# Start-up and first two steps re-scheduled across all queues: gathers, first shift banks, low parts, scratch stores

A Trainium2 kernel in raw Bass, reviewed for correctness before it was run.

## The reference

~~~python
import numpy as np
import jax
import jax.numpy as jnp
def _softmax(x, axis=-1):
    return jax.nn.softmax(x, axis=axis)
def _gelu(x):
    return jax.nn.gelu(x, approximate=True)
def _silu(x):
    return jax.nn.silu(x)
def _sigmoid(x):
    return jax.nn.sigmoid(x)
def _layernorm(x, axis=-1, eps=1e-05):
    m = jnp.mean(x, axis=axis, keepdims=True)
    v = jnp.var(x, axis=axis, keepdims=True)
    return (x - m) / jnp.sqrt(v + eps)
def _scatter_add(tgt, idx, src, axis=0):
    return tgt.at[idx].add(src)
def _segment_sum(src, seg, n):
    return jax.ops.segment_sum(src, seg, n)
kernel_name = 'mk_dlrm_tower_d1_rec_r8_dcca1a'
def setup_inputs(seed: int=0):
    np.random.seed(seed)
    _w = jnp.asarray
    def _rec_inputs():
        import jax
        import jax.numpy as jnp
        _tk = jax.random.key(seed)
        dense_ctx = jax.random.normal(jax.random.fold_in(_tk, 190), (1024, 16), jnp.float32)
        ids = jnp.stack([jax.random.randint(jax.random.fold_in(_tk, 200 + f), (1024,), 0, v, jnp.int32) for f, v in enumerate([12500, 1250, 12500, 125000, 12500, 1250, 1250, 1000, 1000, 1250, 12500, 12500, 125000, 125000, 1250, 12500, 12500, 125000, 1250, 1000, 1000, 125000, 125000, 125000, 125000, 1000, 12500, 125000, 12500, 1250, 125000, 1000])], axis=1)
        tbl_0 = 0.05 * jax.random.normal(jax.random.fold_in(_tk, 500 + 0), (12500, 16), jnp.float32)
        tbl_1 = 0.05 * jax.random.normal(jax.random.fold_in(_tk, 500 + 1), (1250, 16), jnp.float32)
        tbl_2 = 0.05 * jax.random.normal(jax.random.fold_in(_tk, 500 + 2), (12500, 16), jnp.float32)
        tbl_3 = 0.05 * jax.random.normal(jax.random.fold_in(_tk, 500 + 3), (125000, 16), jnp.float32)
        tbl_4 = 0.05 * jax.random.normal(jax.random.fold_in(_tk, 500 + 4), (12500, 16), jnp.float32)
        tbl_5 = 0.05 * jax.random.normal(jax.random.fold_in(_tk, 500 + 5), (1250, 16), jnp.float32)
        tbl_6 = 0.05 * jax.random.normal(jax.random.fold_in(_tk, 500 + 6), (1250, 16), jnp.float32)
        tbl_7 = 0.05 * jax.random.normal(jax.random.fold_in(_tk, 500 + 7), (1000, 16), jnp.float32)
        tbl_8 = 0.05 * jax.random.normal(jax.random.fold_in(_tk, 500 + 8), (1000, 16), jnp.float32)
        tbl_9 = 0.05 * jax.random.normal(jax.random.fold_in(_tk, 500 + 9), (1250, 16), jnp.float32)
        tbl_10 = 0.05 * jax.random.normal(jax.random.fold_in(_tk, 500 + 10), (12500, 16), jnp.float32)
        tbl_11 = 0.05 * jax.random.normal(jax.random.fold_in(_tk, 500 + 11), (12500, 16), jnp.float32)
        tbl_12 = 0.05 * jax.random.normal(jax.random.fold_in(_tk, 500 + 12), (125000, 16), jnp.float32)
        tbl_13 = 0.05 * jax.random.normal(jax.random.fold_in(_tk, 500 + 13), (125000, 16), jnp.float32)
        tbl_14 = 0.05 * jax.random.normal(jax.random.fold_in(_tk, 500 + 14), (1250, 16), jnp.float32)
        tbl_15 = 0.05 * jax.random.normal(jax.random.fold_in(_tk, 500 + 15), (12500, 16), jnp.float32)
        tbl_16 = 0.05 * jax.random.normal(jax.random.fold_in(_tk, 500 + 16), (12500, 16), jnp.float32)
        tbl_17 = 0.05 * jax.random.normal(jax.random.fold_in(_tk, 500 + 17), (125000, 16), jnp.float32)
        tbl_18 = 0.05 * jax.random.normal(jax.random.fold_in(_tk, 500 + 18), (1250, 16), jnp.float32)
        tbl_19 = 0.05 * jax.random.normal(jax.random.fold_in(_tk, 500 + 19), (1000, 16), jnp.float32)
        tbl_20 = 0.05 * jax.random.normal(jax.random.fold_in(_tk, 500 + 20), (1000, 16), jnp.float32)
        tbl_21 = 0.05 * jax.random.normal(jax.random.fold_in(_tk, 500 + 21), (125000, 16), jnp.float32)
        tbl_22 = 0.05 * jax.random.normal(jax.random.fold_in(_tk, 500 + 22), (125000, 16), jnp.float32)
        tbl_23 = 0.05 * jax.random.normal(jax.random.fold_in(_tk, 500 + 23), (125000, 16), jnp.float32)
        tbl_24 = 0.05 * jax.random.normal(jax.random.fold_in(_tk, 500 + 24), (125000, 16), jnp.float32)
        tbl_25 = 0.05 * jax.random.normal(jax.random.fold_in(_tk, 500 + 25), (1000, 16), jnp.float32)
        tbl_26 = 0.05 * jax.random.normal(jax.random.fold_in(_tk, 500 + 26), (12500, 16), jnp.float32)
        tbl_27 = 0.05 * jax.random.normal(jax.random.fold_in(_tk, 500 + 27), (125000, 16), jnp.float32)
        tbl_28 = 0.05 * jax.random.normal(jax.random.fold_in(_tk, 500 + 28), (12500, 16), jnp.float32)
        tbl_29 = 0.05 * jax.random.normal(jax.random.fold_in(_tk, 500 + 29), (1250, 16), jnp.float32)
        tbl_30 = 0.05 * jax.random.normal(jax.random.fold_in(_tk, 500 + 30), (125000, 16), jnp.float32)
        tbl_31 = 0.05 * jax.random.normal(jax.random.fold_in(_tk, 500 + 31), (1000, 16), jnp.float32)
        _rk = jax.random.fold_in(_tk, 7)
        W_top1 = 0.0693375 * jax.random.normal(jax.random.fold_in(_tk, 801), (208, 512), jnp.float32)
        W_top2 = 0.0441942 * jax.random.normal(jax.random.fold_in(_tk, 802), (512, 256), jnp.float32)
        W_top3 = 0.0625 * jax.random.normal(jax.random.fold_in(_tk, 803), (256, 1), jnp.float32)
        b_top1 = jnp.zeros((512,), jnp.float32)
        b_top2 = jnp.zeros((256,), jnp.float32)
        return (dense_ctx, ids, tbl_0, tbl_1, tbl_2, tbl_3, tbl_4, tbl_5, tbl_6, tbl_7, tbl_8, tbl_9, tbl_10, tbl_11, tbl_12, tbl_13, tbl_14, tbl_15, tbl_16, tbl_17, tbl_18, tbl_19, tbl_20, tbl_21, tbl_22, tbl_23, tbl_24, tbl_25, tbl_26, tbl_27, tbl_28, tbl_29, tbl_30, tbl_31, W_top1, b_top1, W_top2, b_top2, W_top3)
    dense_ctx, ids, tbl_0, tbl_1, tbl_2, tbl_3, tbl_4, tbl_5, tbl_6, tbl_7, tbl_8, tbl_9, tbl_10, tbl_11, tbl_12, tbl_13, tbl_14, tbl_15, tbl_16, tbl_17, tbl_18, tbl_19, tbl_20, tbl_21, tbl_22, tbl_23, tbl_24, tbl_25, tbl_26, tbl_27, tbl_28, tbl_29, tbl_30, tbl_31, W_top1, b_top1, W_top2, b_top2, W_top3 = _rec_inputs()
    def _L0_rec_setup():
        import jax, jax.numpy as jnp
        import numpy as np
        B, M, D = (2048, 32, 16)
        LAYERS = [64, 64, 64]
        key = jax.random.key(seed)
        ks = jax.random.split(key, 4)
        inp = {'embeddings': jax.random.normal(ks[0], (B, M, D), dtype=jnp.float32)}
        hk_1 = M
        for i, hk in enumerate(LAYERS):
            scale = (2.0 / (M * hk_1 + hk)) ** 0.5
            inp[f'W{i}'] = jax.random.normal(ks[i + 1], (M, hk_1, hk), dtype=jnp.float32) * scale
            hk_1 = hk
        return inp
    _L0_rec_all = _L0_rec_setup()
    _L0_rec_in = {k: v for k, v in _L0_rec_all.items() if k in ('W0', 'W1', 'W2')}
    del _L0_rec_all
    return {'dense_ctx': dense_ctx, 'ids': ids, 'tbl_0': tbl_0, 'tbl_1': tbl_1, 'tbl_2': tbl_2, 'tbl_3': tbl_3, 'tbl_4': tbl_4, 'tbl_5': tbl_5, 'tbl_6': tbl_6, 'tbl_7': tbl_7, 'tbl_8': tbl_8, 'tbl_9': tbl_9, 'tbl_10': tbl_10, 'tbl_11': tbl_11, 'tbl_12': tbl_12, 'tbl_13': tbl_13, 'tbl_14': tbl_14, 'tbl_15': tbl_15, 'tbl_16': tbl_16, 'tbl_17': tbl_17, 'tbl_18': tbl_18, 'tbl_19': tbl_19, 'tbl_20': tbl_20, 'tbl_21': tbl_21, 'tbl_22': tbl_22, 'tbl_23': tbl_23, 'tbl_24': tbl_24, 'tbl_25': tbl_25, 'tbl_26': tbl_26, 'tbl_27': tbl_27, 'tbl_28': tbl_28, 'tbl_29': tbl_29, 'tbl_30': tbl_30, 'tbl_31': tbl_31, 'W_top1': W_top1, 'b_top1': b_top1, 'W_top2': W_top2, 'b_top2': b_top2, 'W_top3': W_top3, 'L0_rec_W0': _L0_rec_in['W0'], 'L0_rec_W1': _L0_rec_in['W1'], 'L0_rec_W2': _L0_rec_in['W2']}
def reference(dense_ctx, ids, tbl_0, tbl_1, tbl_2, tbl_3, tbl_4, tbl_5, tbl_6, tbl_7, tbl_8, tbl_9, tbl_10, tbl_11, tbl_12, tbl_13, tbl_14, tbl_15, tbl_16, tbl_17, tbl_18, tbl_19, tbl_20, tbl_21, tbl_22, tbl_23, tbl_24, tbl_25, tbl_26, tbl_27, tbl_28, tbl_29, tbl_30, tbl_31, W_top1, b_top1, W_top2, b_top2, W_top3, L0_rec_W0, L0_rec_W1, L0_rec_W2):
    import jax
    import jax.numpy as jnp
    def _L0_rec_ref(embeddings, W0, W1, W2):
        import jax, jax.numpy as jnp
        import numpy as np
        B, M, D = (2048, 32, 16)
        LAYERS = [64, 64, 64]
        x0 = embeddings
        xk = x0
        outs = []
        for W in (W0, W1, W2):
            xk = jax.nn.relu(jnp.einsum('bmd,bhd,mhk->bkd', x0, xk, W))
            outs.append(jnp.sum(xk, axis=2))
        return jnp.concatenate(outs, axis=1)
    e = jnp.stack([tbl_0[ids[:, 0]], tbl_1[ids[:, 1]], tbl_2[ids[:, 2]], tbl_3[ids[:, 3]], tbl_4[ids[:, 4]], tbl_5[ids[:, 5]], tbl_6[ids[:, 6]], tbl_7[ids[:, 7]], tbl_8[ids[:, 8]], tbl_9[ids[:, 9]], tbl_10[ids[:, 10]], tbl_11[ids[:, 11]], tbl_12[ids[:, 12]], tbl_13[ids[:, 13]], tbl_14[ids[:, 14]], tbl_15[ids[:, 15]], tbl_16[ids[:, 16]], tbl_17[ids[:, 17]], tbl_18[ids[:, 18]], tbl_19[ids[:, 19]], tbl_20[ids[:, 20]], tbl_21[ids[:, 21]], tbl_22[ids[:, 22]], tbl_23[ids[:, 23]], tbl_24[ids[:, 24]], tbl_25[ids[:, 25]], tbl_26[ids[:, 26]], tbl_27[ids[:, 27]], tbl_28[ids[:, 28]], tbl_29[ids[:, 29]], tbl_30[ids[:, 30]], tbl_31[ids[:, 31]]], axis=1)
    z = _L0_rec_ref(e, L0_rec_W0, L0_rec_W1, L0_rec_W2)
    z = z.reshape(z.shape[0], -1)
    h = jnp.concatenate([z, dense_ctx], axis=1)
    h = jnp.maximum(h @ W_top1 + b_top1, 0.0)
    h = jnp.maximum(h @ W_top2 + b_top2, 0.0)
    y = h @ W_top3
    return y
_drawn_inputs = setup_inputs
def setup_inputs(seed=0):
    import zlib
    import numpy as np
    out = dict(_drawn_inputs(seed))
    spreads = {'b_top1': (0.0, 2.0), 'b_top2': (0.0, 0.8)}
    factors = {'tbl_0': 8.0,
     'tbl_1': 8.0,
     'tbl_2': 8.0,
     'tbl_3': 8.0,
     'tbl_4': 8.0,
     'tbl_5': 8.0,
     'tbl_6': 8.0,
     'tbl_7': 8.0,
     'tbl_8': 8.0,
     'tbl_9': 8.0,
     'tbl_10': 8.0,
     'tbl_11': 8.0,
     'tbl_12': 8.0,
     'tbl_13': 8.0,
     'tbl_14': 8.0,
     'tbl_15': 8.0,
     'tbl_16': 8.0,
     'tbl_17': 8.0,
     'tbl_18': 8.0,
     'tbl_19': 8.0,
     'tbl_20': 8.0,
     'tbl_21': 8.0,
     'tbl_22': 8.0,
     'tbl_23': 8.0,
     'tbl_24': 8.0,
     'tbl_25': 8.0,
     'tbl_26': 8.0,
     'tbl_27': 8.0,
     'tbl_28': 8.0,
     'tbl_29': 8.0,
     'tbl_30': 8.0,
     'tbl_31': 8.0,
     'L0_rec_W0': 3.626,
     'L0_rec_W1': 8.0,
     'L0_rec_W2': 8.0,
     'dense_ctx': 7.609}
    for name, (base, spread) in spreads.items():
        noise = np.random.default_rng([zlib.crc32(name.encode()), seed]).standard_normal(out[name].shape)
        drawn = base * np.exp(spread * noise) if base else spread * noise
        out[name] = jnp.asarray(drawn.astype(out[name].dtype))
    for name, factor in factors.items():
        out[name] = (out[name] * factor).astype(out[name].dtype)
    return out
~~~

## The kernel before

This version passed the check below.

~~~python
from contextlib import ExitStack
import concourse.bass as bass
from concourse import mybir
F32 = mybir.dt.float32
F32R = mybir.dt.float32r
I32 = mybir.dt.int32
ALU = mybir.AluOpType
ACT = mybir.ActivationFunctionType
AX_X = mybir.AxisListType.X
P = 128
BATCH = 1024
FIELDS = 32
DIM = 16
MAPS = 64
DENSE = 16
HID1, HID2 = 512, 256
ROWS = [12500, 1250, 12500, 125000, 12500, 1250, 1250, 1000, 1000, 1250, 12500, 12500, 125000, 125000, 1250,
        12500, 12500, 125000, 1250, 1000, 1000, 125000, 125000, 125000, 125000, 1000, 12500, 125000, 12500,
        1250, 125000, 1000]
COLS = BATCH * DIM
HALF = 512
PAIR = 2 * HALF
STEPS = COLS // PAIR
STEP_B = BATCH // STEPS
HALF_B = STEP_B // 2
QUART = P // FIELDS
GATHERS = STEP_B // QUART
GROUP = 2
TILES = FIELDS * MAPS // P
POOL_TILES = 3
GROUPS = -(-(TILES - POOL_TILES) // GROUP)
TWICE = 4
TWICE_GROUPS = TWICE // GROUP
GROUP_TILES = [range(GROUP * g, min(GROUP * (g + 1), TILES - POOL_TILES)) for g in range(GROUPS)]
POOL_RANGE = range(TILES - POOL_TILES, TILES)
SHIFT_TILES = 4
SHIFT_GROUPS = SHIFT_TILES // GROUP
SHIFT_RANGES = [range(GROUP * g, GROUP * (g + 1)) for g in range(SHIFT_GROUPS)]
LOW_BEFORE = 3
SHIFT_BEHIND = 5
X0_BEFORE = 2
POOL_BEFORE = 5
EARLY_GATHERS = 11
BANKS = 2 * SHIFT_TILES
RING = 4
PER_STEP = 2 * GROUPS + SHIFT_GROUPS
X0_LOADS = 16 * QUART
def first(s):
    return isinstance(s, int) and s == 0
def cin_tower_kernel(nc, table, ids, id_offset, dense_t, w0_a, w0_b, w0_sq, w1, w2, shifts,
                     wt1_a, wt1_b, bt1, wt2, bt2, wt3, x0_rows, x0_parts, out):
    with ExitStack() as ctx:
        def sb(name, shape, dt=F32):
            return ctx.enter_context(nc.sbuf_tensor(name, shape, dt))
        def bank(name):
            return ctx.enter_context(nc.psum_tensor(name, [P, HALF], F32))
        def sem(name):
            return ctx.enter_context(nc.semaphore(name))
        ids_sb = sb("ids_sb", [P, BATCH // QUART], I32)
        off_sb = sb("off_sb", [P, GATHERS], I32)
        row_sb = sb("row_sb", [P, 2, GATHERS], I32)
        emb = sb("emb", [P, 2, GATHERS * DIM])
        emb_hi = sb("emb_hi", [P, 2, GATHERS * DIM], F32R)
        emb_lo = sb("emb_lo", [P, 2, GATHERS * DIM], F32R)
        shifts_sb = sb("shifts_sb", [2 * FIELDS, SHIFT_TILES, P], F32R)
        x0hl = sb("x0hl", [2 * FIELDS, PAIR], F32R)
        w0s_sb = sb("w0s_sb", [P, SHIFT_TILES, MAPS])
        wsq_sb = sb("wsq_sb", [P, MAPS])
        w1_sb = sb("w1_sb", [P, TILES, MAPS])
        w2_sb = sb("w2_sb", [P, TILES, MAPS])
        x0x4 = sb("x0x4", [P, PAIR])
        x0sh = sb("x0sh", [P, SHIFT_TILES, PAIR])
        x0bc = sb("x0bc", [P, TILES + TWICE + POOL_TILES, PAIR])
        prod = sb("prod", [P, RING, GROUP, PAIR])
        squares = sb("squares", [P, PAIR])
        pool_prod = sb("pool_prod", [P, POOL_TILES, PAIR])
        shifts_in = pool_prod[0:2 * FIELDS, 0, 0:SHIFT_TILES * P].rearrange("p (t c) -> p t c", c=P)
        w0a_sb = pool_prod[:, 1, 0:SHIFT_TILES * MAPS].rearrange("p (t k) -> p t k", k=MAPS)
        w0b_sb = pool_prod[:, 1, SHIFT_TILES * MAPS:2 * SHIFT_TILES * MAPS].rearrange("p (t k) -> p t k", k=MAPS)
        wsq_in = pool_prod[:, 2, 0:MAPS]
        x1_sb = sb("x1_sb", [P, 2, HALF])
        x2_sb = sb("x2_sb", [P, 2, HALF])
        relu = sb("relu", [P, 3, HALF])
        z = sb("z", [P, 3, STEPS * HALF_B])
        zt_a = x0bc[:, 3, :]
        zt_b = x0bc[0:MAPS + DENSE, 0, :]
        wt1a_sb = x0bc[:, 1, 0:HID1]
        wt1b_sb = x0bc[0:MAPS + DENSE, 1, HID1:2 * HID1]
        wt2_sb = x0bc[:, 2, :].rearrange("p (k n) -> p k n", n=HID2)
        wt3_sb = sb("wt3_sb", [P, HID2 // P])
        bt1_sb = sb("bt1_sb", [P, HID1 // P])
        bt2_sb = sb("bt2_sb", [P, HID2 // P])
        h1 = x0bc[:, 5:7, :].rearrange("p a (b n) -> p (a b) n", b=2)
        h2 = x0bc[:, 7:8, :].rearrange("p a (b n) -> p (a b) n", b=2)
        y_sb = x0bc[0:1, 4, :]
        y0_ps, y1_ps, y2_ps = bank("y0_ps"), bank("y1_ps"), bank("y2_ps")
        shift_ps = bank("shift_ps")
        x1_ps = ctx.enter_context(nc.psum_tensor("x1_ps", [P, 2, HALF], F32))
        x2_ps = ctx.enter_context(nc.psum_tensor("x2_ps", [P, 2, HALF], F32))
        mlp_ps = [x1_ps[:, 0, :], x1_ps[:, 1, :], x2_ps[:, 0, :], x2_ps[:, 1, :]]
        ids_in = sem("ids_in")
        weights_in = sem("weights_in")
        mlp_in = sem("mlp_in")
        gathered = [sem(f"gathered{i}") for i in range(2)]
        scratch_out = [sem(f"scratch_out{i}") for i in range(2)]
        x0_in = sem("x0_in")
        x0hl_in = sem("x0hl_in")
        high_done = sem("high_done")
        low_done = sem("low_done")
        shifted = sem("shifted")
        shift_copied = sem("shift_copied")
        bc_in = [sem(f"bc_in{g}") for g in range(GROUPS)]
        bc_pool_in = sem("bc_pool_in")
        w0_ready = sem("w0_ready")
        products = sem("products")
        products_used = sem("products_used")
        pool_products = sem("pool_products")
        pool_products_used = sem("pool_products_used")
        x0_placed = sem("x0_placed")
        squared = sem("squared")
        squares_used = sem("squares_used")
        relu_done = [sem(f"relu{l}_done") for l in range(3)]
        spread_done = [sem(f"spread{l}_done") for l in range(2)]
        copied = [sem(f"copied{l}") for l in range(2)]
        summed = [sem(f"summed{l}") for l in range(3)]
        zt_ready = sem("zt_ready")
        mlp_mm = sem("mlp_mm")
        mlp_act = sem("mlp_act")
        stored = sem("stored")
        def layer0_end(s):
            return SHIFT_GROUPS if first(s) else s * PER_STEP - (GROUPS - SHIFT_GROUPS)
        def layer1_end(s):
            return PER_STEP * s + SHIFT_GROUPS + GROUPS
        def layer2_end(s, last=False):
            return PER_STEP * s + SHIFT_GROUPS + PER_STEP - (SHIFT_GROUPS if last else 0)
        def place(turn, t):
            if turn == 1 and t < TWICE:
                return TILES + t
            if turn == 1 and t >= POOL_RANGE[0]:
                return TILES + TWICE + t - POOL_RANGE[0]
            return t
        assert PER_STEP % RING == 0
        def slot0(s):
            return 0 if first(s) else (SHIFT_GROUPS + GROUPS) % RING
        SLOT1 = SHIFT_GROUPS % RING
        def slot2(last=False):
            return (SHIFT_GROUPS + GROUPS + (0 if last else SHIFT_GROUPS)) % RING
        block = ctx.enter_context(nc.Block())
        def cols(s):
            return bass.ds(s * PAIR, PAIR)
        @block.sync
        def _(sp):
            sp.dma_start(ids_sb[:], ids).then_inc(ids_in, 16)
            sp.dma_start(off_sb[:], id_offset).then_inc(ids_in, 16)
            for dst, src in ((w0a_sb, w0_a), (w0b_sb, w0_b), (wsq_in, w0_sq), (w1_sb[:], w1), (w2_sb[:], w2),
                             (shifts_in, shifts)):
                sp.dma_start(dst, src).then_inc(weights_in, 16)
            def store_scratch(s, turn):
                sp.wait_ge(low_done, s + 1)
                for rows, part in ((x0_rows[:, cols(s)], emb[:]), (x0_parts[0:FIELDS, cols(s)], emb_hi[:]),
                                   (x0_parts[FIELDS:2 * FIELDS, cols(s)], emb_lo[:])):
                    sp.dma_start(rows.rearrange("f (q c) -> f q c", q=QUART),
                                 part.bitcast(F32)[:, turn, :]).then_inc(scratch_out[turn], 16)
            def load_parts(s, turn, n):
                if not first(s):
                    sp.wait_ge(shifted, s * BANKS)
                sp.wait_ge(scratch_out[turn], n * 48)
                sp.dma_start(x0hl[:].bitcast(F32), x0_parts[:, cols(s)]).then_inc(x0hl_in, 16)
            def load_x0(s):
                for g in range(QUART):
                    sp.dma_start(x0x4[FIELDS * g:FIELDS * (g + 1), :], x0_rows[:, cols(s)]).then_inc(x0_in, 16)
            def load_broadcast(s, turn, tiles, arrived):
                view = x0_rows[:, cols(s)].rearrange("(t h) c -> h t c", h=2)
                a, b = tiles[0], tiles[-1] + 1
                to = place(turn, a)
                for h in range(2):
                    sp.dma_start(x0bc[MAPS * h:MAPS * (h + 1), to:to + b - a, :],
                                 view[h, a:b].unsqueeze(0).to_broadcast([MAPS, b - a, PAIR])).then_inc(arrived, 16)
            def step(s, turn, n=None):
                if not first(s):
                    sp.wait_ge(products, layer2_end(s - 1))
                for g in range(TWICE_GROUPS):
                    load_broadcast(s + 1, 1 - turn, GROUP_TILES[g], bc_in[g])
                if not first(s):
                    sp.wait_ge(pool_products, s * 2)
                load_broadcast(s + 1, 1 - turn, POOL_RANGE, bc_pool_in)
                if n is not None:
                    store_scratch(s + 2, turn)
                    load_parts(s + 2, turn, n)
                for g in range(TWICE_GROUPS, GROUPS):
                    if g == X0_BEFORE and n is not None:
                        sp.wait_ge(products_used, layer0_end(s + 1))
                        load_x0(s + 2)
                    sp.wait_ge(products, layer2_end(s) - GROUPS + g + 1)
                    load_broadcast(s + 1, 1 - turn, GROUP_TILES[g], bc_in[g])
            store_scratch(0, 0)
            load_parts(0, 0, 1)
            load_x0(0)
            for g in range(GROUPS):
                load_broadcast(0, 0, GROUP_TILES[g], bc_in[g])
                if g == 1:
                    load_broadcast(0, 0, POOL_RANGE, bc_pool_in)
            store_scratch(1, 1)
            load_parts(1, 1, 1)
            sp.wait_ge(products_used, layer0_end(0))
            load_x0(1)
            step(0, 0, 2)
            with sp.Fori(0, (STEPS - 4) // 2) as i:
                step(i * 2 + 1, 1, i + 2)
                step(i * 2 + 2, 0, i + 3)
            step(STEPS - 3, 1, STEPS // 2)
            step(STEPS - 2, 0)
            sp.wait_ge(products, layer2_end(STEPS - 2))
            for dst, src in ((wt1a_sb, wt1_a), (wt1b_sb, wt1_b), (wt2_sb, wt2), (wt3_sb[:], wt3),
                             (bt1_sb[:], bt1), (bt2_sb[:], bt2), (zt_b[MAPS:, :], dense_t)):
                sp.dma_start(dst, src).then_inc(mlp_in, 16)
            sp.wait_ge(mlp_act, 2 * (HID1 // P + HID2 // P + 1))
            sp.dma_start(out.rearrange("b o -> o b"), y_sb).then_inc(stored, 16)
            sp.wait_ge(stored, 16)
        @block.gpsimd
        def _(pool):
            pool.wait_ge(ids_in, 32)
            def rows(s, turn, n, reuse=True):
                if reuse:
                    pool.wait_ge(scratch_out[turn], n * 48)
                pool.tensor_tensor(row_sb[:, turn, :], ids_sb[:, bass.ds(s * GATHERS, GATHERS)], off_sb[:], ALU.add)
                pool.drain()
            def gather(turn, part):
                for n in range(GATHERS)[part]:
                    pool.indirect_dma_start(emb[:, turn, DIM * n:DIM * (n + 1)], None, table,
                                            bass.IndirectOffsetOnAxis(row_sb[:, turn, n:n + 1], 0)
                                            ).then_inc(gathered[turn], 16)
            def square(s):
                pool.wait_ge(x0_in, X0_LOADS * (s + 1))
                if not first(s):
                    pool.wait_ge(squares_used, s)
                pool.tensor_tensor(squares[:], x0x4[:], x0x4[:], ALU.mult).then_inc(squared, 1)
            def layer(s, turn, l, x):
                pool.wait_ge(copied[l - 1], 4 * (s + 1))
                if l == 1:
                    pool.wait_ge(bc_pool_in, 32 * (s + 1))
                if not (first(s) and l == 1):
                    pool.wait_ge(pool_products_used, s * 2 + l - 1)
                at = place(turn, POOL_RANGE[0])
                pool.tensor_tensor(pool_prod[:], x0bc[:, at:at + POOL_TILES, :],
                                   x[:].rearrange("p h c -> p (h c)").unsqueeze(1).to_broadcast([P, POOL_TILES, PAIR]),
                                   ALU.mult).then_inc(pool_products, 1)
            def step(s, turn, n=None):
                layer(s, turn, 1, x1_sb)
                if not (isinstance(s, int) and s == STEPS - 1):
                    square(s + 1)
                if n is not None:
                    rows(s + 3, 1 - turn, n)
                    gather(1 - turn, slice(0, EARLY_GATHERS))
                layer(s, turn, 2, x2_sb)
                if n is not None:
                    gather(1 - turn, slice(EARLY_GATHERS, GATHERS))
            rows(0, 0, 0, reuse=False)
            gather(0, slice(None))
            rows(1, 1, 0, reuse=False)
            gather(1, slice(None))
            square(0)
            rows(2, 0, 1)
            gather(0, slice(None))
            pool.wait_ge(w0_ready, 4)
            step(0, 0, 1)
            with pool.Fori(0, (STEPS - 4) // 2) as i:
                step(i * 2 + 1, 1, i + 2)
                step(i * 2 + 2, 0, i + 2)
            for s in range(STEPS - 3, STEPS):
                step(s, s % 2)
        @block.vector
        def _(dve):
            dve.wait_ge(weights_in, 16 * 6)
            dve.tensor_tensor(w0s_sb[:], w0a_sb, w0b_sb, ALU.add).then_inc(w0_ready, 1)
            dve.tensor_scalar(wsq_sb[:], wsq_in, 1.0 / QUART, None, ALU.mult).then_inc(w0_ready, 1)
            dve.wait_ge(w0_ready, 1)
            own = slice(P - FIELDS, P)
            dve.tensor_copy(w0s_sb[own, SHIFT_TILES - 1, :], w0a_sb[own, SHIFT_TILES - 1, :]).then_inc(w0_ready, 1)
            def product(end, slot, count, left, right, fresh=False):
                if not fresh:
                    dve.wait_ge(products_used, end - RING)
                right = right[:].rearrange("p h c -> p (h c)").unsqueeze(1).to_broadcast([P, count, PAIR])
                dve.tensor_tensor(prod[:, slot, 0:count, :], left, right, ALU.mult).then_inc(products, 1)
            def low(s, turn, n):
                dve.wait_ge(high_done, s + 1)
                if not (isinstance(n, int) and n == 1):
                    dve.wait_ge(scratch_out[turn], (n - 1) * 48)
                dve.tensor_tensor(emb_lo[:, turn, :], emb[:, turn, :], emb_hi[:, turn, :].bitcast(F32),
                                  ALU.subtract).then_inc(low_done, 1)
            def layer0(s):
                dve.wait_ge(x0_placed, s + 1)
                for g in range(SHIFT_GROUPS):
                    dve.wait_ge(shift_copied, BANKS * s + 2 * GROUP * (g + 1))
                    end = layer0_end(s) - SHIFT_GROUPS + g + 1
                    product(end, (slot0(s) + g) % RING, GROUP, x0sh[:, GROUP * g:GROUP * (g + 1), :], x1_ps, first(s))
            def layer(s, turn, l, x, slot, end, low_of=None):
                dve.wait_ge(spread_done[l - 1], 4 * (s + 1))
                for g in range(GROUPS):
                    if low_of is not None and g == LOW_BEFORE:
                        low(*low_of)
                    if l == 1:
                        dve.wait_ge(bc_in[g], 32 * (s + 1))
                    at, count = place(turn, GROUP_TILES[g][0]), len(GROUP_TILES[g])
                    product(end - GROUPS + g + 1, (slot + g) % RING, count, x0bc[:, at:at + count, :], x,
                            first(s) and l == 1 and SHIFT_GROUPS + g < RING)
            def sums(s, l):
                dve.wait_ge(relu_done[l], s + 1)
                dve.tensor_reduce(z[:, l, bass.ds(s * HALF_B, HALF_B)],
                                  relu[:, l, :].rearrange("p (b d) -> p b d", d=DIM), AX_X,
                                  ALU.add).then_inc(summed[l], 1)
            def step(s, turn, n=None, last=False):
                layer(s, turn, 1, x1_ps, SLOT1, layer1_end(s), None if n is None else (s + 2, turn, n))
                sums(s, 0)
                if not first(s):
                    sums(s - 1, 2)
                if not last:
                    layer0(s + 1)
                layer(s, turn, 2, x2_ps, slot2(last), layer2_end(s, last))
                sums(s, 1)
            dve.tensor_copy(shifts_sb[:], shifts_in).then_inc(w0_ready, 1)
            low(0, 0, 1)
            low(1, 1, 1)
            layer0(0)
            step(0, 0, 2)
            with dve.Fori(0, (STEPS - 4) // 2) as i:
                step(i * 2 + 1, 1, i + 2)
                step(i * 2 + 2, 0, i + 3)
            step(STEPS - 3, 1, STEPS // 2)
            step(STEPS - 2, 0)
            step(STEPS - 1, 1, last=True)
            sums(STEPS - 1, 2)
            for l in range(3):
                dve.wait_ge(summed[l], STEPS)
            for l, dst in enumerate((zt_a[0:MAPS, :], zt_a[MAPS:P, :], zt_b[0:MAPS, :])):
                halves = dst.rearrange("p (s h b) -> p s h b", h=2, b=HALF_B)
                for h in range(2):
                    dve.tensor_copy(halves[:, :, h, :],
                                    z[MAPS * h:MAPS * (h + 1), l, :].rearrange("p (s b) -> p s b", b=HALF_B)
                                    ).then_inc(zt_ready, 1)
        @block.scalar
        def _(act):
            def high(s, turn, n):
                act.wait_ge(gathered[turn], n * 16 * GATHERS)
                if not (isinstance(n, int) and n == 1):
                    act.wait_ge(scratch_out[turn], (n - 1) * 48)
                act.activation(emb_hi[:, turn, :], emb[:, turn, :], ACT.Copy).then_inc(high_done, 1)
            def copy_shifts(s):
                for k in range(BANKS):
                    act.wait_ge(shifted, BANKS * s + k + 1)
                    act.activation(x0sh[:, k // 2, HALF * (k % 2):HALF * (k % 2 + 1)], shift_ps[:],
                                   ACT.Copy).then_inc(shift_copied, 1)
            def place_x0(s):
                act.wait_ge(x0_in, X0_LOADS * (s + 1))
                if not first(s):
                    act.wait_ge(products, layer1_end(s - 1))
                act.activation(x1_ps[:].rearrange("p h c -> p (h c)"), x0x4[:], ACT.Copy).then_inc(x0_placed, 1)
            def finish(s, l, ps, x=None, x_sb=None):
                if x is not None:
                    for to, done in ((x, spread_done[l]), (x_sb, copied[l])):
                        for h in range(2):
                            for copy in range(2):
                                act.activation(to[MAPS * copy:MAPS * (copy + 1), h, :],
                                               ps[MAPS * h:MAPS * (h + 1), :], ACT.Relu).then_inc(done, 1)
                if not first(s):
                    act.wait_ge(summed[l], s)
                act.activation(relu[:, l, :], ps[:], ACT.Relu).then_inc(relu_done[l], 1)
            def step(s, turn=None, n=None, last=False):
                if turn is not None:
                    high(s + 2, turn, n)
                if first(s):
                    copy_shifts(1)
                if not last:
                    place_x0(s + 1)
                act.wait_ge(products_used, layer1_end(s))
                finish(s, 1, y1_ps, x2_ps, x2_sb)
                if not last:
                    act.wait_ge(products_used, layer0_end(s + 1))
                    finish(s + 1, 0, y0_ps, x1_ps, x1_sb)
                if turn is not None:
                    copy_shifts(s + 2)
                act.wait_ge(products_used, layer2_end(s, last))
                finish(s, 2, y2_ps)
            high(0, 0, 1)
            place_x0(0)
            copy_shifts(0)
            high(1, 1, 1)
            act.wait_ge(products_used, layer0_end(0))
            finish(0, 0, y0_ps, x1_ps, x1_sb)
            step(0, 0, 2)
            with act.Fori(0, (STEPS - 4) // 2) as i:
                step(i * 2 + 1, 1, i + 2)
                step(i * 2 + 2, 0, i + 3)
            step(STEPS - 3, 1, STEPS // 2)
            step(STEPS - 2)
            step(STEPS - 1, last=True)
            act.wait_ge(mlp_in, 16 * 7)
            n = 0
            for c in range(2):
                for j in range(HID1 // P):
                    n += 1
                    act.wait_ge(mlp_mm, n)
                    act.activation(h1[:, j, :], mlp_ps[(n - 1) % 4], ACT.Relu,
                                   bias=bt1_sb[:, j:j + 1]).then_inc(mlp_act, 1)
                for j in range(HID2 // P):
                    n += 1
                    act.wait_ge(mlp_mm, n)
                    act.activation(h2[:, j, :], mlp_ps[(n - 1) % 4], ACT.Relu,
                                   bias=bt2_sb[:, j:j + 1]).then_inc(mlp_act, 1)
                n += 1
                act.wait_ge(mlp_mm, n)
                act.activation(y_sb[:, HALF * c:HALF * (c + 1)], mlp_ps[(n - 1) % 4][0:1, :],
                               ACT.Copy).then_inc(mlp_act, 1)
        @block.tensor
        def _(pe):
            def contract(ps, w, moving, first, final):
                for h in range(2):
                    last = pe.matmul(ps[MAPS * h:MAPS * (h + 1), :], w, moving[:, HALF * h:HALF * (h + 1)],
                                     start=first, stop=final)
                return last
            def shift(s, k):
                if k == 0:
                    pe.wait_ge(x0hl_in, 16 * (s + 1))
                if not (first(s) and k == 0):
                    pe.wait_ge(shift_copied, BANKS * s + k)
                pe.matmul(shift_ps[:], shifts_sb[:, k // 2, :], x0hl[:, HALF * (k % 2):HALF * (k % 2 + 1)],
                          start=True, stop=True).then_inc(shifted, 1)
            def groups(end, slot, tiles, ps, w, start, pool_number=None, shifts_of=None):
                for g, group in enumerate(tiles):
                    if g == POOL_BEFORE:
                        pe.wait_ge(pool_products, pool_number)
                        for t in POOL_RANGE:
                            last = contract(ps, w[:, t, :], pool_prod[:, t - POOL_RANGE[0], :], False, False)
                        last.then_inc(pool_products_used, 1)
                    pe.wait_ge(products, end - len(tiles) + g + 1)
                    for t in group:
                        if shifts_of is not None and 0 <= t - SHIFT_BEHIND < BANKS:
                            shift(shifts_of, t - SHIFT_BEHIND)
                        last = contract(ps, w[:, t, :], prod[:, (slot + g) % RING, t - group[0], :],
                                        start and t == 0, g == len(tiles) - 1 and t == group[-1])
                    last.then_inc(products_used, 1)
            def layer0(s):
                if not first(s):
                    pe.wait_ge(relu_done[0], s)
                pe.wait_ge(squared, s + 1)
                contract(y0_ps, wsq_sb[:], squares[:], True, False).then_inc(squares_used, 1)
                groups(layer0_end(s), slot0(s), SHIFT_RANGES, y0_ps, w0s_sb, False)
            def layer(s, l, ps, w, slot, end, shifts_of=None):
                if not first(s):
                    pe.wait_ge(relu_done[l], s)
                groups(end, slot, GROUP_TILES, ps, w, True, s * 2 + l, shifts_of)
            def step(s, more=True, last=False):
                layer(s, 1, y1_ps, w1_sb, SLOT1, layer1_end(s), 1 if first(s) else None)
                if not last:
                    layer0(s + 1)
                layer(s, 2, y2_ps, w2_sb, slot2(last), layer2_end(s, last), s + 2 if more else None)
            pe.wait_ge(w0_ready, 4)
            pe.wait_ge(weights_in, 16 * 6)
            for k in range(BANKS):
                shift(0, k)
            layer0(0)
            step(0)
            with pe.Fori(1, STEPS - 2) as s:
                step(s)
            step(STEPS - 2, more=False)
            step(STEPS - 1, more=False, last=True)
            pe.wait_ge(zt_ready, 6)
            pe.wait_ge(mlp_in, 16 * 7)
            n = 0
            def target():
                if n >= 4:
                    pe.wait_ge(mlp_act, n - 3)
                return mlp_ps[n % 4]
            for c in range(2):
                b = slice(HALF * c, HALF * (c + 1))
                for j in range(HID1 // P):
                    ps = target()
                    out_f = slice(P * j, P * (j + 1))
                    pe.matmul(ps, wt1a_sb[:, out_f], zt_a[:, b], start=True, stop=False)
                    pe.matmul(ps, wt1b_sb[:, out_f], zt_b[:, b], start=False, stop=True).then_inc(mlp_mm, 1)
                    n += 1
                for j in range(HID2 // P):
                    ps = target()
                    pe.wait_ge(mlp_act, n - j)
                    for k in range(HID1 // P):
                        last = pe.matmul(ps, wt2_sb[:, k, P * j:P * (j + 1)], h1[:, k, :], start=k == 0,
                                         stop=k == HID1 // P - 1)
                    last.then_inc(mlp_mm, 1)
                    n += 1
                ps = target()
                pe.wait_ge(mlp_act, n)
                for k in range(HID2 // P):
                    last = pe.matmul(ps[0:1, :], wt3_sb[:, k:k + 1], h2[:, k, :], start=k == 0,
                                     stop=k == HID2 // P - 1)
                last.then_inc(mlp_mm, 1)
                n += 1
def kernel(**inputs):
    import numpy as np
    import concourse.bacc as bacc
    from concourse.bass_utils import run_bass_kernel_spmd
    get = {k: np.asarray(v) for k, v in inputs.items()}
    w0 = get["L0_rec_W0"]
    m = np.arange(FIELDS)
    shift = QUART * np.arange(SHIFT_TILES)[None, None, :] + np.arange(QUART)[:, None, None] + 1
    other = (m[None, :, None] + shift) % FIELDS
    own = np.broadcast_to(m[None, :, None], other.shape)
    pick = other.reshape(P, SHIFT_TILES).T[None] == m[:, None, None]
    offsets = np.concatenate([[0], np.cumsum(ROWS)[:-1]]).astype(np.int32)
    def rows_of(w):
        return w.reshape(TILES, P, MAPS).transpose(1, 0, 2)
    arrays = {
        "table": np.concatenate([get[f"tbl_{f}"] for f in range(FIELDS)], axis=0),
        "ids": get["ids"].T.reshape(FIELDS, STEPS, QUART, GATHERS).transpose(0, 2, 1, 3).reshape(P, -1),
        "id_offset": np.repeat(offsets, QUART)[:, None].repeat(GATHERS, axis=1),
        "dense_t": get["dense_ctx"].T,
        "w0_a": w0[own, other].reshape(P, SHIFT_TILES, MAPS),
        "w0_b": w0[other, own].reshape(P, SHIFT_TILES, MAPS),
        "w0_sq": np.tile(w0[m, m], (QUART, 1)),
        "w1": rows_of(get["L0_rec_W1"]),
        "w2": rows_of(get["L0_rec_W2"]),
        "shifts": np.tile(pick.astype(np.float32), (2, 1, 1)),
        "wt1_a": get["W_top1"][0:P],
        "wt1_b": get["W_top1"][P:],
        "bt1": get["b_top1"].reshape(HID1 // P, P).T,
        "wt2": get["W_top2"].reshape(HID1 // P, P, HID2).transpose(1, 0, 2),
        "bt2": get["b_top2"].reshape(HID2 // P, P).T,
        "wt3": get["W_top3"].reshape(HID2 // P, P).T,
    }
    arrays = {k: np.ascontiguousarray(a) for k, a in arrays.items()}
    nc = bacc.Bacc("TRN2", target_bir_lowering=False, num_devices=1)
    args = [nc.dram_tensor(k, a.shape, mybir.dt.from_np(a.dtype), kind="ExternalInput").ap()
            for k, a in arrays.items()]
    x0_rows = nc.dram_tensor("x0_rows", [FIELDS, COLS], F32, kind="Internal").ap()
    x0_parts = nc.dram_tensor("x0_parts", [2 * FIELDS, COLS], F32, kind="Internal").ap()
    out = nc.dram_tensor("out", [BATCH, 1], F32, kind="ExternalOutput").ap()
    cin_tower_kernel(nc, *args, x0_rows, x0_parts, out)
    r = run_bass_kernel_spmd(nc, [arrays], core_ids=[0])
    return r.results[0]["out"]
~~~

## The change

The change shortens the pipeline's prologue. Row numbers for the first three steps are computed in one Pool instruction, and the gathers for steps 1 and 2 are interleaved with the squares and the first pool layer, so that step 0 does not queue behind them. The first step's shift matmuls rotate over four PSUM banks that are idle at that time, so TensorE does not wait for each copy. Splitting of steps 1 and 2 and storing and loading of step 2 move later, and step 1 is peeled on TensorE and ScalarE so that the shifts for step 2 run in its first layer.

~~~diff
--- before.py
+++ after.py
@@ -40,8 +40,11 @@
 SHIFT_BEHIND = 5
 X0_BEFORE = 2
 POOL_BEFORE = 5
 EARLY_GATHERS = 11
+FIRST_GATHERS = 8
+BEFORE_SQUARES = 10
+FIRST_BANKS = 4
 BANKS = 2 * SHIFT_TILES
 RING = 4
 PER_STEP = 2 * GROUPS + SHIFT_GROUPS
 X0_LOADS = 16 * QUART
@@ -57,8 +60,9 @@
         def sem(name):
             return ctx.enter_context(nc.semaphore(name))
         ids_sb = sb("ids_sb", [P, BATCH // QUART], I32)
         off_sb = sb("off_sb", [P, GATHERS], I32)
+        row_first = sb("row_first", [P, 3, GATHERS], I32)
         row_sb = sb("row_sb", [P, 2, GATHERS], I32)
         emb = sb("emb", [P, 2, GATHERS * DIM])
         emb_hi = sb("emb_hi", [P, 2, GATHERS * DIM], F32R)
         emb_lo = sb("emb_lo", [P, 2, GATHERS * DIM], F32R)
@@ -144,8 +148,10 @@
             return 0 if first(s) else (SHIFT_GROUPS + GROUPS) % RING
         SLOT1 = SHIFT_GROUPS % RING
         def slot2(last=False):
             return (SHIFT_GROUPS + GROUPS + (0 if last else SHIFT_GROUPS)) % RING
+        def shift_bank(s, k):
+            return [shift_ps[:], y1_ps[:], y2_ps[:], x2_ps[:, 0, :]][k % FIRST_BANKS] if first(s) else shift_ps[:]
         block = ctx.enter_context(nc.Block())
         def cols(s):
             return bass.ds(s * PAIR, PAIR)
         @block.sync
@@ -183,26 +189,35 @@
                     load_broadcast(s + 1, 1 - turn, GROUP_TILES[g], bc_in[g])
                 if not first(s):
                     sp.wait_ge(pool_products, s * 2)
                 load_broadcast(s + 1, 1 - turn, POOL_RANGE, bc_pool_in)
-                if n is not None:
+                if n is not None and not first(s):
                     store_scratch(s + 2, turn)
                     load_parts(s + 2, turn, n)
                 for g in range(TWICE_GROUPS, GROUPS):
-                    if g == X0_BEFORE and n is not None:
+                    if g == X0_BEFORE and n is not None and not first(s):
                         sp.wait_ge(products_used, layer0_end(s + 1))
                         load_x0(s + 2)
                     sp.wait_ge(products, layer2_end(s) - GROUPS + g + 1)
                     load_broadcast(s + 1, 1 - turn, GROUP_TILES[g], bc_in[g])
+                if first(s):
+                    store_scratch(2, 0)
+                    load_parts(2, 0, n)
+                    sp.wait_ge(products_used, layer0_end(1))
+                    load_x0(2)
             store_scratch(0, 0)
             load_parts(0, 0, 1)
             load_x0(0)
             for g in range(GROUPS):
+                if g == 3:
+                    sp.wait_ge(gathered[1], 16 * GATHERS)
                 load_broadcast(0, 0, GROUP_TILES[g], bc_in[g])
-                if g == 1:
+                if g == 0:
                     load_broadcast(0, 0, POOL_RANGE, bc_pool_in)
-            store_scratch(1, 1)
-            load_parts(1, 1, 1)
+                if g == 3:
+                    store_scratch(1, 1)
+                if g == 4:
+                    load_parts(1, 1, 1)
             sp.wait_ge(products_used, layer0_end(0))
             load_x0(1)
             step(0, 0, 2)
             with sp.Fori(0, (STEPS - 4) // 2) as i:
@@ -219,17 +234,16 @@
             sp.wait_ge(stored, 16)
         @block.gpsimd
         def _(pool):
             pool.wait_ge(ids_in, 32)
-            def rows(s, turn, n, reuse=True):
-                if reuse:
-                    pool.wait_ge(scratch_out[turn], n * 48)
+            def rows(s, turn, n):
+                pool.wait_ge(scratch_out[turn], n * 48)
                 pool.tensor_tensor(row_sb[:, turn, :], ids_sb[:, bass.ds(s * GATHERS, GATHERS)], off_sb[:], ALU.add)
                 pool.drain()
-            def gather(turn, part):
+            def gather(turn, row, part):
                 for n in range(GATHERS)[part]:
                     pool.indirect_dma_start(emb[:, turn, DIM * n:DIM * (n + 1)], None, table,
-                                            bass.IndirectOffsetOnAxis(row_sb[:, turn, n:n + 1], 0)
+                                            bass.IndirectOffsetOnAxis(row[:, n:n + 1], 0)
                                             ).then_inc(gathered[turn], 16)
             def square(s):
                 pool.wait_ge(x0_in, X0_LOADS * (s + 1))
                 if not first(s):
@@ -246,23 +260,32 @@
                                    x[:].rearrange("p h c -> p (h c)").unsqueeze(1).to_broadcast([P, POOL_TILES, PAIR]),
                                    ALU.mult).then_inc(pool_products, 1)
             def step(s, turn, n=None):
                 layer(s, turn, 1, x1_sb)
+                if first(s):
+                    pool.wait_ge(scratch_out[0], 48)
+                    gather(0, row_first[:, 2], slice(0, FIRST_GATHERS))
                 if not (isinstance(s, int) and s == STEPS - 1):
                     square(s + 1)
-                if n is not None:
+                row = row_sb[:, 1 - turn]
+                if first(s):
+                    gather(0, row_first[:, 2], slice(FIRST_GATHERS, None))
+                elif n is not None:
                     rows(s + 3, 1 - turn, n)
-                    gather(1 - turn, slice(0, EARLY_GATHERS))
+                    gather(1 - turn, row, slice(0, EARLY_GATHERS))
                 layer(s, turn, 2, x2_sb)
-                if n is not None:
-                    gather(1 - turn, slice(EARLY_GATHERS, GATHERS))
-            rows(0, 0, 0, reuse=False)
-            gather(0, slice(None))
-            rows(1, 1, 0, reuse=False)
-            gather(1, slice(None))
+                if first(s):
+                    rows(3, 1, n)
+                    gather(1, row, slice(None))
+                elif n is not None:
+                    gather(1 - turn, row, slice(EARLY_GATHERS, None))
+            pool.tensor_tensor(row_first[:], ids_sb[:, 0:3 * GATHERS].rearrange("p (s n) -> p s n", s=3),
+                               off_sb[:].unsqueeze(1).to_broadcast([P, 3, GATHERS]), ALU.add)
+            pool.drain()
+            gather(0, row_first[:, 0], slice(None))
+            gather(1, row_first[:, 1], slice(0, BEFORE_SQUARES))
             square(0)
-            rows(2, 0, 1)
-            gather(0, slice(None))
+            gather(1, row_first[:, 1], slice(BEFORE_SQUARES, None))
             pool.wait_ge(w0_ready, 4)
             step(0, 0, 1)
             with pool.Fori(0, (STEPS - 4) // 2) as i:
                 step(i * 2 + 1, 1, i + 2)
@@ -293,12 +316,12 @@
                 for g in range(SHIFT_GROUPS):
                     dve.wait_ge(shift_copied, BANKS * s + 2 * GROUP * (g + 1))
                     end = layer0_end(s) - SHIFT_GROUPS + g + 1
                     product(end, (slot0(s) + g) % RING, GROUP, x0sh[:, GROUP * g:GROUP * (g + 1), :], x1_ps, first(s))
-            def layer(s, turn, l, x, slot, end, low_of=None):
+            def layer(s, turn, l, x, slot, end, low_of=None, low_before=LOW_BEFORE):
                 dve.wait_ge(spread_done[l - 1], 4 * (s + 1))
                 for g in range(GROUPS):
-                    if low_of is not None and g == LOW_BEFORE:
+                    if low_of is not None and g == low_before:
                         low(*low_of)
                     if l == 1:
                         dve.wait_ge(bc_in[g], 32 * (s + 1))
                     at, count = place(turn, GROUP_TILES[g][0]), len(GROUP_TILES[g])
@@ -309,19 +332,22 @@
                 dve.tensor_reduce(z[:, l, bass.ds(s * HALF_B, HALF_B)],
                                   relu[:, l, :].rearrange("p (b d) -> p b d", d=DIM), AX_X,
                                   ALU.add).then_inc(summed[l], 1)
             def step(s, turn, n=None, last=False):
-                layer(s, turn, 1, x1_ps, SLOT1, layer1_end(s), None if n is None else (s + 2, turn, n))
+                low_of = None if n is None else (s + 2, turn, n)
+                if first(s):
+                    layer(0, 0, 1, x1_ps, SLOT1, layer1_end(0), (1, 1, 1), 1)
+                else:
+                    layer(s, turn, 1, x1_ps, SLOT1, layer1_end(s), low_of)
                 sums(s, 0)
                 if not first(s):
                     sums(s - 1, 2)
                 if not last:
                     layer0(s + 1)
-                layer(s, turn, 2, x2_ps, slot2(last), layer2_end(s, last))
+                layer(s, turn, 2, x2_ps, slot2(last), layer2_end(s, last), low_of if first(s) else None)
                 sums(s, 1)
             dve.tensor_copy(shifts_sb[:], shifts_in).then_inc(w0_ready, 1)
             low(0, 0, 1)
-            low(1, 1, 1)
             layer0(0)
             step(0, 0, 2)
             with dve.Fori(0, (STEPS - 4) // 2) as i:
                 step(i * 2 + 1, 1, i + 2)
@@ -344,12 +370,12 @@
                 act.wait_ge(gathered[turn], n * 16 * GATHERS)
                 if not (isinstance(n, int) and n == 1):
                     act.wait_ge(scratch_out[turn], (n - 1) * 48)
                 act.activation(emb_hi[:, turn, :], emb[:, turn, :], ACT.Copy).then_inc(high_done, 1)
-            def copy_shifts(s):
-                for k in range(BANKS):
+            def copy_shifts(s, part=slice(None)):
+                for k in range(BANKS)[part]:
                     act.wait_ge(shifted, BANKS * s + k + 1)
-                    act.activation(x0sh[:, k // 2, HALF * (k % 2):HALF * (k % 2 + 1)], shift_ps[:],
+                    act.activation(x0sh[:, k // 2, HALF * (k % 2):HALF * (k % 2 + 1)], shift_bank(s, k),
                                    ACT.Copy).then_inc(shift_copied, 1)
             def place_x0(s):
                 act.wait_ge(x0_in, X0_LOADS * (s + 1))
                 if not first(s):
@@ -365,34 +391,37 @@
                 if not first(s):
                     act.wait_ge(summed[l], s)
                 act.activation(relu[:, l, :], ps[:], ACT.Relu).then_inc(relu_done[l], 1)
             def step(s, turn=None, n=None, last=False):
-                if turn is not None:
+                if turn is not None and not first(s):
                     high(s + 2, turn, n)
-                if first(s):
-                    copy_shifts(1)
+                if isinstance(s, int) and s < 2:
+                    copy_shifts(s + 1)
                 if not last:
                     place_x0(s + 1)
                 act.wait_ge(products_used, layer1_end(s))
                 finish(s, 1, y1_ps, x2_ps, x2_sb)
                 if not last:
                     act.wait_ge(products_used, layer0_end(s + 1))
                     finish(s + 1, 0, y0_ps, x1_ps, x1_sb)
-                if turn is not None:
+                if first(s):
+                    high(2, turn, n)
+                elif turn is not None:
                     copy_shifts(s + 2)
                 act.wait_ge(products_used, layer2_end(s, last))
                 finish(s, 2, y2_ps)
             high(0, 0, 1)
+            copy_shifts(0, slice(0, BANKS // 2))
             place_x0(0)
-            copy_shifts(0)
-            high(1, 1, 1)
+            copy_shifts(0, slice(BANKS // 2, None))
             act.wait_ge(products_used, layer0_end(0))
             finish(0, 0, y0_ps, x1_ps, x1_sb)
+            high(1, 1, 1)
             step(0, 0, 2)
-            with act.Fori(0, (STEPS - 4) // 2) as i:
+            step(1, 1, 2)
+            with act.Fori(1, (STEPS - 2) // 2) as i:
+                step(i * 2, 0, i + 2)
                 step(i * 2 + 1, 1, i + 2)
-                step(i * 2 + 2, 0, i + 3)
-            step(STEPS - 3, 1, STEPS // 2)
             step(STEPS - 2)
             step(STEPS - 1, last=True)
             act.wait_ge(mlp_in, 16 * 7)
             n = 0
@@ -420,11 +449,13 @@
                 return last
             def shift(s, k):
                 if k == 0:
                     pe.wait_ge(x0hl_in, 16 * (s + 1))
-                if not (first(s) and k == 0):
+                if not first(s):
                     pe.wait_ge(shift_copied, BANKS * s + k)
-                pe.matmul(shift_ps[:], shifts_sb[:, k // 2, :], x0hl[:, HALF * (k % 2):HALF * (k % 2 + 1)],
+                elif k >= FIRST_BANKS:
+                    pe.wait_ge(shift_copied, k - FIRST_BANKS + 1)
+                pe.matmul(shift_bank(s, k), shifts_sb[:, k // 2, :], x0hl[:, HALF * (k % 2):HALF * (k % 2 + 1)],
                           start=True, stop=True).then_inc(shifted, 1)
             def groups(end, slot, tiles, ps, w, start, pool_number=None, shifts_of=None):
                 for g, group in enumerate(tiles):
                     if g == POOL_BEFORE:
@@ -449,19 +480,21 @@
                 if not first(s):
                     pe.wait_ge(relu_done[l], s)
                 groups(end, slot, GROUP_TILES, ps, w, True, s * 2 + l, shifts_of)
             def step(s, more=True, last=False):
-                layer(s, 1, y1_ps, w1_sb, SLOT1, layer1_end(s), 1 if first(s) else None)
+                layer(s, 1, y1_ps, w1_sb, SLOT1, layer1_end(s), s + 1 if isinstance(s, int) and s < 2 else None)
                 if not last:
                     layer0(s + 1)
-                layer(s, 2, y2_ps, w2_sb, slot2(last), layer2_end(s, last), s + 2 if more else None)
+                layer(s, 2, y2_ps, w2_sb, slot2(last), layer2_end(s, last),
+                      s + 2 if more and not first(s) else None)
             pe.wait_ge(w0_ready, 4)
             pe.wait_ge(weights_in, 16 * 6)
             for k in range(BANKS):
                 shift(0, k)
             layer0(0)
             step(0)
-            with pe.Fori(1, STEPS - 2) as s:
+            step(1)
+            with pe.Fori(2, STEPS - 2) as s:
                 step(s)
             step(STEPS - 2, more=False)
             step(STEPS - 1, more=False, last=True)
             pe.wait_ge(zt_ready, 6)
~~~

## The check

The check is the build for the chip, then a run in the instruction-level simulator with its race detector on. The run must end, and the outputs must be finite and agree with the reference within bounds. The ways it can end:

A. it passes
B. a data race: two accesses to the same memory (SBUF, PSUM or DRAM) that nothing orders, a PSUM bank conflict among them
C. a semaphore race: a wait that different increments can meet, or an increment or clear that is not ordered with a wait and can change what the wait sees
D. deadlock or hang: instructions wait on each other for ever, whether the build finds the cycle, the simulator stops, or the run times out
E. NaN or inf turns up in an output or on the way
F. wrong values: finite, but they differ from the reference by more than the check allows
G. a read of memory that was never written or still holds another tile's data, or an access out of bounds
H. the build refuses the kernel: no space, an operand or instruction that the hardware rules do not allow, or a check of the builder such as low-precision accumulation
I. the chip stops the program with an error

## The review, before the run

The values used are STEPS=16, GROUPS=7, SHIFT_GROUPS=2, PER_STEP=16, BANKS=8 and GATHERS=16.

**Rotating shift banks, the riskiest part.** For s=0 the banks are `shift_ps`, `y1_ps`, `y2_ps` and `x2_ps[:, 0, :]`.
- Shift k≥4 waits `shift_copied >= k-3`, so the copy of shift k-4 from the same bank has finished.
- `y1_ps` is next written by layer 1 of step 0. That waits `products >= 3`, and DVE makes product 3 only after `layer0(0)` waited `shift_copied >= 8`. `y2_ps` comes later still.
- - `x2_ps` is next written by ScalarE in `finish(0, 1)`, which follows the wait `products_used >= 9`, and those products include ones that DVE makes only after the same `shift_copied >= 8`.
- `shift(1, 0)` waits `shift_copied >= 8`, which covers `shift_ps`.
- The first matmul into each of `y1_ps` and `y2_ps` starts an accumulation group, so old contents do not matter.

**Shift and copy pairing.** TensorE does shift 0 up front, shift 1 in layer 1 of step 0, and shifts 2 and 3 in layers 1 and 2 of step 1. Shifts 4..15 follow in layer 2 of `Fori(2, 14)`. ScalarE copies 1 in step 0, 2 and 3 in step 1, and 4..15 in `Fori(1, 7)`. The order matches. `x0sh` is rewritten for step 2 only after `shifted >= 17`. TensorE reaches that after `products >= 21`, past the readers of `layer0(1)`, which are products 10 and 11.

**Gather counts.** Turn 0 gets 16 gathers for step 0, then 8+8 for step 2, so `gathered[0]` reaches 512. `high(2, 0, 2)` waits for 512. Turn 1 gets 10+6, then 16 after `rows(3, 1, 1)`, giving 512 for `high(3, 1, 2)`. In the ScalarE loop, i=1 gives high(4) and high(5) with n=3, and i=6 gives high(14) and high(15) with n=8. All are right.

**`emb` reuse.** Step 2's gathers wait `scratch_out[0] >= 48`. That follows `low_done >= 1`, which follows `high_done >= 1`, so every reader of turn 0 is done. Step 3's gathers wait `scratch_out[1] >= 48` likewise.

**Row numbers.** `row_first` is written once, drained and never overwritten. `row_sb[:, 1]` is first written by `rows(3, 1, n)`. It is rewritten at n=2 after `scratch_out[1] >= 96`, when step 3's gathers have landed. Columns 0:48 of `ids_sb` are steps 0, 1 and 2, as the host layout gives them.

**Deadlock, step 0.**
- DVE's `low(1, 1, 1)` before group 1 needs `high(1)`. That needs `finish(0, 0)` and `gathered[1] >= 256`, and neither needs a layer-1 product.
- SP at g==3 waits for the same gathers. The last six follow `square(0)`, whose `load_x0(0)` is already issued.
- TensorE stops at t=5 for `x0hl_in >= 32`. SP issues that after `low_done >= 2`, `shifted >= 8` and `scratch_out[1] >= 48`, all reachable.
- `low(2, 0, 2)` sits in layer 2 at group 3. `high(2)` follows `finish(1, 0)`, which needs `products_used >= 11`, and those products precede layer 2.
- SP's late `store_scratch(2, 0)` follows waits up to `products >= 18`, and DVE reaches 18 without it.

**Deadlock, step 1.** `high(3)` needs only Pool's step-0 tail. `shift(2, 0)` needs `x0hl_in >= 48`, issued at the end of SP's step 0. `load_parts(3)` waits `shifted >= 24`, met inside layer 1, and shift 3 uses it in layer 2.

**`x0x4` and `x0hl`.** `load_x0(2)` waits `products_used >= 11`, which implies that `square(1)` and `place_x0(1)` are done. `load_parts(s)` always waits `shifted >= 8*s`.

**Semaphores, the place that deserves the least trust.** Step 1's loads add to `bc_in[1]` and `bc_pool_in` with no explicit order after step 0's waits on 32. The earlier version had the same open order and passed. `bc_in[0]` is now ordered through `low_done >= 2`. SP's new `gathered[1]` wait precedes the store that releases further gathers.

**Space.** `row_first` adds 192 bytes per partition to about 207,328, under the roughly 208 KiB usable by the Trainium skill's SBUF page. PSUM stays at eight banks.

**Numerics.** The arithmetic is unchanged. The integer row add stays far below 2^24.

Chances: A 88, B 4, C 2, D 2, E 0.5, F 1, G 1, H 1, I 0.5.

Forecast: A

## The result

The version passed the check.

## Which parts matter

Each of these was run through the same check:

- the change without its part at lines 187 to 196 (from `if n is not None:`) of the kernel before: passed the check
- the change without its part at lines 385 to 463 (from `place_x0(0)`) of the kernel before: read memory that it had not written, or went out of bounds ("RuntimeError: Attempt to read data for psum tensor y1_ps (id: 2) accessed memory that's uninitialized")

## Why

The version passed. Two runs, each with one part left out, show whether the check depends on that part.

**The rotating banks.** `shift_bank(s, k)` gives the first step `shift_ps`, `y1_ps`, `y2_ps` and `x2_ps[:, 0, :]` in turn. Three things keep this right.
- Writer and reader use the same table. TensorE writes `shift_bank(s, k)`, and ScalarE copies `shift_bank(s, k)` after `act.wait_ge(shifted, BANKS * s + k + 1)`.
- A bank is rewritten only after its copy. Shift k≥4 waits `shift_copied >= k - FIRST_BANKS + 1`, so shift 4 waits for 1, which is copy 0. One less would let shift 4 overwrite `shift_ps` under copy 0 (not run).
- The banks go back to their owners afterwards. Layer 1 of step 0 writes `y1_ps` only after `products` reaches 3. DVE makes that product after `layer0(0)` has waited for `shift_copied` up to 8.

The change without its part at lines 385 to 463 supports the first point. There TensorE again writes only `shift_ps[:]`, while `copy_shifts` still reads `shift_bank(s, k)`. Copy 1 therefore reads `y1_ps`, which no matmul has written, and the run stopped at an uninitialised read of `y1_ps`. That part also holds the ScalarE prologue order and the peeled step 1, which this early stop says nothing about.

**The peeled step 1.** ScalarE's `copy_shifts(s + 1)` for s=1 waits for `shifted` 17. It comes before `place_x0(2)`. TensorE issues that shift in layer 1 of step 1, because `isinstance(s, int) and s < 2` holds there.

Had TensorE kept `Fori(1, ...)`, s would be a loop variable and no call would issue shift 2. ScalarE would wait at `shifted` 17 ahead of `place_x0(2)`. DVE's `layer0(2)` would wait for `x0_placed`, and TensorE's `layer0(2)` for products 26 and 27 (not run).

**Splitting step 1 late.** `low(1, 1, 1)` now sits before group 1 of layer 1 in step 0. It needs `high(1, 1, 1)`, which follows `finish(0, 0, ...)` and 256 on `gathered[1]`. None of these needs a product of layer 1. The last six of the sixteen gathers follow `square(0)`, whose loads SP has issued before its new `gathered[1]` wait. So the chain runs to its end.

**Reuse of `emb` and the row numbers.** The step 2 gathers wait for 48 on `scratch_out[0]`, which comes after both the high and low parts of step 0. `row_first` is written once, drained and never overwritten. `rows(3, 1, n)` waits for 48 on `scratch_out[1]` before the step 3 gathers.

**SP's order in step 0.** The change moves the store and loads for step 2 to the end of SP's step 0. Leaving this part out (lines 187 to 196) also passed. The late place is therefore not needed to pass the check. With the early place SP waits for `low_done` 3 sooner, and DVE reaches `low(2, 0, 2)` using broadcasts already requested.

**Not settled.** Step 1's loads on `bc_in[1]` and `bc_pool_in` are issued with no wait that follows step 0's waits for 32 on them. The check accepted this, and no run isolates it. No run times the change either.

## On a chip

The DMA page of the Trainium skill says that when two DMAs in flight share a semaphore, a wait can be met before the earlier one has fully landed. By the code, SP waits on neither semaphore between the step 0 and step 1 loads on `bc_in[1]` and `bc_pool_in`. What stands between them is the order of the queue and SP's waits on other work, `scratch_out[1]` among them. No chip run is shown.

## The review in hindsight

The forecast of A was right. The deciding step was the work on the rotating banks, which the review put first: "Shift k≥4 waits `shift_copied >= k-3`, so the copy of shift k-4 from the same bank has finished." Together with the count that gives `y1_ps` back only after `shift_copied >= 8`, it settled the reuse of the rotating banks. The left-out part that broke the run touched the same banks but failed in another way, because its writer did not use the table. The review's shift and copy pairing also accounted for steps 0 to 15 on TensorE and 1 to 15 on ScalarE.

One step was weak. `bc_in[1]` and `bc_pool_in` were closed with "The earlier version had the same open order and passed." That predicts what the check will say, but it does not show that the loads are ordered. The review did name it as the place deserving the least trust, which was fair.

## What to carry to other kernels

When a buffer becomes a rotation over several banks, check that writer and reader use the same table, that each reuse waits for the copy that many turns back, and that borrowed banks are free before their owner writes. In the run that left out the writer's side here, the reader reached a bank nobody had written. When steps are peeled out of a loop, list on each engine which step's work every call does, so that each piece is issued once and in the order its waiter expects.
